# A change to a kernel

A Trainium2 kernel in raw Bass. Each change is traced through the code before it is run; then its result is given, and at the end why.

## The inputs

From the reference program:

~~~python
kernel_name = 'mk_flamingo_gated_d4_seqx_r8_c74a87'
~~~

The reference program's inputs, by name, type and shape:

~~~text
x: float32 [16, 128, 256]
ctx_2048: float32 [16, 128, 256]
mask_BxS2_bk0: bool [16, 128]
g_xattn: float32 [4]
g_ffn: float32 [4]
L0_xattn_decay: float32 []
L0_xattn_W_in: float32 [256, 256]
L0_xattn_b_in: float32 [256]
L0_xattn_W_out: float32 [256, 256]
L0_xattn_b_out: float32 [256]
L0_xattn_gamma: float32 [256]
L0_xattn_beta: float32 [256]
L0_ffn_weight: float32 [256, 256]
L0_ffn_scale_weight: float32 [256]
L0_ffn_bias: float32 [256]
L1_ffn_router_w: float32 [16, 256]
L1_ffn_w_gate: float32 [16, 256, 176]
L1_ffn_w_up: float32 [16, 256, 176]
L1_ffn_w_down: float32 [16, 176, 256]
L1_ffn_sh_gate: float32 [256, 704]
L1_ffn_sh_up: float32 [256, 704]
L1_ffn_sh_down: float32 [704, 256]
L1_ffn_sh_gate_w: float32 [256, 1]
L2_xattn_Wq: float32 [256, 256]
L2_xattn_Wk: float32 [256, 256]
L2_xattn_Wv: float32 [256, 256]
L2_ffn_wa: float32 [256, 16]
L2_ffn_rg: float32 [16, 256, 128]
L2_ffn_rgb: float32 [16, 128]
L2_ffn_rw1: float32 [16, 256, 128]
L2_ffn_rb1: float32 [16, 128]
L2_ffn_rw2: float32 [16, 128, 256]
L2_ffn_rb2: float32 [16, 256]
L2_ffn_sg: float32 [2, 256, 128]
L2_ffn_sgb: float32 [2, 128]
L2_ffn_sw1: float32 [2, 256, 128]
L2_ffn_sb1: float32 [2, 128]
L2_ffn_sw2: float32 [2, 128, 256]
L2_ffn_sb2: float32 [2, 256]
L3_xattn_gamma: float32 []
L3_ffn_gate_weight: float32 [16, 256]
L3_ffn_expert_bias: float32 [16]
L3_ffn_gate_proj: float32 [16, 128, 256]
L3_ffn_up_proj: float32 [16, 128, 256]
L3_ffn_down_proj: float32 [16, 256, 128]
L3_ffn_shared_gate: float32 [128, 256]
L3_ffn_shared_up: float32 [128, 256]
L3_ffn_shared_down: float32 [256, 128]
~~~

## The kernel

This version passes the check below. Parts that the changes do not touch are left out, as marked.

~~~python
import itertools
from contextlib import ExitStack
import concourse.bass as bass
from concourse import mybir
F32 = mybir.dt.float32
BF16 = mybir.dt.bfloat16
I32 = mybir.dt.int32
U8 = mybir.dt.uint8
ALU = mybir.AluOpType
ACT = mybir.ActivationFunctionType
AX = mybir.AxisListType
ds = bass.ds
P = 128
NB = 16
D = 256
C = D // P
NE = 16
W = D + 8
# ... lines 19 to 25 left out
ROUTED = -(-((4 * NB * P + NE * (P - 1)) // P) // 8) * 8
# ... lines 27 to 31 left out
class Chain:
    def __init__(self, eng, sem, base=0):
        self.eng, self.sem, self.base, self.n = eng, sem, base, 0
    def __call__(self, ins):
        ins.then_inc(self.sem, 1)
        self.n += 1
        self.eng.wait_ge(self.sem, self.base + self.n)
        return ins
def flat(ap):
    return ap.rearrange("p a b -> p (a b)")
# ... lines 42 to 83 left out
def _build(nc, io, top):
# ... lines 85 to 87 left out
    bank = [top.enter_context(nc.psum_tensor(f"bank{i}", [P, 512], F32)) for i in range(8)]
# ... lines 89 to 104 left out
    rows = sb("rows", [P, 2, 4, D])
# ... lines 106 to 110 left out
    small, at = {"mask": sb("mask", [P, NB, P], U8), "l2_b2": sb("l2_b2", [P, D])}, 0
# ... lines 112 to 124 left out
    turns_past = sb("turns_past", [P, 2, 4], I32)
# ... lines 126 to 132 left out
    slots_in, slots_out, bias_rows = io["slots_in"], io["slots_out"], io["bias_rows"]
# ... lines 134 to 138 left out
    ctxT_loaded, pack_loaded, late_loaded, rest_loaded = (
        top.enter_context(nc.semaphore(n)) for n in ("ctxT_loaded", "pack_loaded", "late_loaded", "rest_loaded"))
    moe_loaded = [top.enter_context(nc.semaphore(f"moe_loaded{i}")) for i in range(3)]
    out_stored = top.enter_context(nc.semaphore("out_stored"))
# ... lines 143 to 148 stand in the diff
    zero_runs = (30, 24, 12)
    def write_zeros(eng, stage):
        of_lane = slots_in.rearrange("(p r) d -> p (r d)", p=P).rearrange("p (k n) -> p k n", n=PIECE)
        nothing = gbias[:].bitcast(F32)[:, 0:PIECE].unsqueeze(1)
# ... lines 153 to 168 left out
    KV_SETUP, KV_LINEAR, KV_ATTENTION, KV_HEADS = range(0, 8), range(8, 10), range(10, 12), range(12, NB)
# ... lines 170 to 173 left out
    def kv_place(home):
        return (row_space[:, 4 * D:6 * D], row_space[:, 6 * D:8 * D], flat(small["l0_win"]), flat(small["l0_wout"]),
                flat(small["l0_w"]))[home]
    def kv_product(out, n):
        for c in range(C):
            last = nc.tensor.matmul(out[:].rearrange("p (s d) -> p s d", s=2), ctxT[:, n, c, :], w_kv[:, :, c, :],
                                    start=(c == 0), stop=(c == C - 1))
        last.then_inc(kv_done, 1)
    def kv_store(act, out, n):
        home = kv_home[n]
        act.wait_ge(kv_done, n + 1)
        if kv_uses(home, n):
            act.wait_ge(kv_stored[home], kv_uses(home, n))
        nc.scalar.copy(kv_place(home), out[:]).then_inc(kv_copied, 1)
        act.wait_ge(kv_copied, n + 1)
        act.dma_start(io["kv"][:, n, :], kv_place(home)).then_inc(kv_stored[home], 16)
# ... lines 190 to 194 left out
    def carver(layer=None):
        names = [k for k, _ in PACKED]
        begin, end = (sum(n for _, n in PACKED[:names.index(k)]) for k in ("l0_gamma", "l1_router"))
        space, at, limit = (pack, [begin], end) if layer == 1 else (weights, [18 * (C * 2 * 128 + D)], WEIGHTS)
# ... lines 199 to 216 left out
    def setup_and_decay(measure, root, stats_ready, rooted, zeroed):
        with ExitStack() as st:
            sem = lambda n: nc.alloc_semaphore(f"l0a_{n}")
            x_in = [sem(f"x_in{i}") for i in range(4)]
            ctx_in = [sem(f"ctx_in{i}") for i in range(4)]
            (cleared, gates_ready, own, cw_ready, based, beta_added, sums_done, sumT_ready, in_done, inT_ready,
             s_done, s_copied, spread, summed, g_ready, x_ready, w_ready) = (
                sem(n) for n in ("cleared", "gates", "own", "cw", "based", "beta", "sums", "sumT", "in", "inT",
# ... lines 225 to 252 left out
            def _(act):
# ... lines 254 to 267 left out
                nc.scalar.copy(summary, bank[1][0:NB, D:2 * D]).then_inc(s_copied, 1)
# ... lines 269 to 271 left out
            def _(pool):
# ... lines 273 to 275 left out
                pool.iota(numbers_i[:], pattern=[[1, ROUTED]], base=0, channel_multiplier=0).then_inc(cleared, 1)
                pool.iota(lanes_i[:], pattern=[[0, 4]], base=1, channel_multiplier=1).then_inc(cleared, 1)
                pool.iota(base_i[:], pattern=[[NB * P, NE]], base=1, channel_multiplier=0).then_inc(cleared, 1)
# ... lines 279 to 283 left out
                nc.gpsimd.affine_select(out=ident[:], in_=ident[:], compare_op=ALU.not_equal, fill=1.0, base=0,
                                        pattern=[[-1, P]], channel_multiplier=1).then_inc(cleared, 1)
# ... lines 286 to 418 left out
    def linear(measure, root, stats_ready, rooted, kept, blocked):
        with ExitStack() as st:
            sem = lambda n: nc.alloc_semaphore(f"l0f_{n}")
# ... lines 422 to 424 left out
            XT, Y = bank[0:2], bank[2:6]
# ... lines 426 to 444 left out
            def _(pe):
                def turn(b):
# ... lines 447 to 466 left out
            def _(act):
# ... lines 468 to 472 left out
                for b in range(NB):
# ... lines 474 to 476 left out
                    nc.scalar.copy(flat(xT[:, b % 2]), XT[b % 2][:, 0:D]).then_inc(xT_ready, 1)
# ... lines 478 to 499 left out
    def masked_attention(measure, root, stats_ready, rooted, kept, blocked):
        carve = carver(1)
        with ExitStack() as st:
            sem = lambda n: nc.alloc_semaphore(f"l1a_{n}")
            (normed, turned, xT_ready, s_ready, m_ready, shift_ready, exp_ready, e_turned, eT_ready, y_ready, own,
             factor_ready, added) = (sem(n) for n in ("normed", "turned", "xT", "s", "m", "shift", "exp", "et", "eT",
# ... lines 506 to 510 left out
            total = carve([P, 2])
            factor = carve([P, 4])
            bias_part = [carve([P, NE]).bitcast(BF16) for _ in range(3)]
            b_parted, b_own, b_out = (sem(n) for n in ("b_part", "b_own", "b_out"))
            block = st.enter_context(nc.Block())
            XT, S, ET, Y = bank[0:2], bank[2:4], bank[4:6], bank[6:8]
# ... lines 517 to 542 left out
            def _(pe):
                pe.wait_ge(ctxT_loaded, 16)
                def turn(b):
# ... lines 546 to 583 left out
            def _(act):
# ... lines 585 to 587 left out
                def copy_x(b):
# ... lines 589 to 591 left out
                    nc.scalar.copy(flat(xT[:, b % 2]), XT[b % 2][:, 0:D]).then_inc(xT_ready, 1)
                def exps(b):
# ... lines 594 to 597 left out
                    nc.scalar.activation(e[:, b % 2, :], score[:, b % 2, :], ACT.Exp, scale=-1.0,
                                         bias=shift[:, b % 2:b % 2 + 1],
                                         accum_out=total[:, b % 2:b % 2 + 1]).then_inc(exp_ready, 1)
# ... lines 601 to 610 left out
            def _(dve):
# ... lines 612 to 626 left out
                def invert(b):
                    nc.vector.reciprocal(factor[:, b % 4:b % 4 + 1], total[:, b % 2:b % 2 + 1]).then_inc(own, 1)
# ... lines 629 to 658 left out
    def many_heads(tiles, scattered):
        H, HD, G, W, N = 32, 8, 4, 32, 8
        ROOT_SCALE = 8192.0
        carve = carver()
        with ExitStack() as st:
            sem = lambda n: nc.alloc_semaphore(f"l2a_{n}")
            (normed, turned, xT_ready, p_ready, squared, sum_ready, root_ready, scaled, qk_turned, q_spread, k_ready,
             lg_ready, v_ready, s_ready, e_ready, pv_done, pvT_ready, turned_back, i_ready, o_ready, added, own,
             pool_own, tri_ready, sel_ready, cnt_copied, placed, route_own, mask_ready, row_added, var_ready, rstd_ready, mean_ready, l_ready, r_normed, cleared, counted) = (
                sem(n) for n in ("normed", "turned", "xT", "p", "sq", "sum", "root", "scaled", "qkt", "q", "k", "lg",
# ... lines 669 to 675 stand in the diff
            sq = flat(small["l0_win"])
            qk = small["l0_wout"]
            pvT = flat(small["l0_w"])
            mean = [carve([P, 2 * H]) for _ in range(2)]
# ... lines 680 to 683 left out
            rowmask = carve([P, 4])
            v = [carve([P, C, G * 4, W]) for _ in range(2)]
            e = carve([P, C * G, 4, P])
            inv = carve([P, H])
            o = carve([P, H, HD])
# ... lines 689 to 705 left out
            block = st.enter_context(nc.Block(no_gpsimd_drain=True))
            S, PV, PROJ, T = bank[0:4], bank[4], bank[5:7], bank[7]
            place = lambda c: slice(2 * HD * c, 2 * HD * c + HD)
            iterations = range(-6, NB + 3)
            def there(b):
                return 0 <= b < NB
            @block.sync
            def _(sp):
# ... lines 714 to 720 stand in the diff
                                         ).then_inc(kv_in[n % 4], 16)
                gu, dn, _, _, shared_dn = moe_views(2)
                gu, each = flat(gu.rearrange("p e c i -> p e (c i)")), C * 2 * MOE[2]["I"]
                sp.dma_start(gu[:, NB * each:], io["l2_gu"][:, NB * each:]).then_inc(moe_loaded[1], 16)
# ... lines 725 to 732 left out
            def _(pool):
                nc.gpsimd.memset(rowmask[:], 1.0).then_inc(mask_ready, 1)
                for i in range(2):
                    nc.gpsimd.memset(v[i][:], 0.0).then_inc(mask_ready, 1)
                pool.wait_ge(mask_ready, 3)
# ... lines 738 to 755 stand in the diff
                        pool.wait_ge(placed, 2)
                    pool.indirect_dma_start(out=slots_in, in_=xn_wide[:, t, :], in_offset=None,
                                            out_offset=bass.IndirectOffsetOnAxis(ap=row_in[:, t, i:i + 1], axis=0)
                                            ).then_inc(scattered, 16)
                sent = itertools.product(range(MIDDLE), range(2))
                def rstds(b):
                    pool.wait_ge(var_ready, b + 5)
                    nc.gpsimd.tensor_tensor(rr[:, b % 2, :], vv[:, b % 2, :], neg_half[:, 0:2],
                                            ALU.pow).then_inc(rstd_ready, 1)
                def roots(b):
# ... lines 766 to 769 left out
                    step(nc.gpsimd.tensor_scalar(y[:].bitcast(I32), m[:].bitcast(I32), -0.5, float(0x5f3759df),
                                                 ALU.mult, ALU.add))
                    for i, three in enumerate((3.0, 12.0, 768.0)):
# ... lines 773 to 778 left out
                    last.then_inc(root_ready, 1)
                    pool.wait_ge(root_ready, b + 1)
                for b in iterations:
                    if -4 <= b <= NB + 1:
# ... lines 783 to 788 stand in the diff
            def _(pe):
                def small_results_taken(b):
                    if there(b - 3):
                        pe.wait_ge(l_ready, b - 2)
# ... lines 793 to 801 left out
                def scores(b, c):
# ... lines 803 to 805 left out
                    for g in range(G):
                        rows = slice(32 * g, 32 * g + 32)
                        if N * b + G * c + g >= 4:
                            pe.wait_ge(e_ready, N * b + G * (c - 1) + g + 1)
                        nc.tensor.matmul(S[g][:], kT[b % 2][rows, c, :],
                                         qm[b % 2][rows, c].rearrange("p j q -> p (j q)"), start=True, stop=True,
                                         tile_position=(32 * g, 0)).then_inc(s_ready, 1)
                def values(b, c):
                    pe.wait_ge(e_ready, N * b + G * (c + 1))
# ... lines 815 to 818 left out
                    for g in range(G):
# ... lines 820 to 859 left out
                def count(b):
                    if b == count_in:
                        pe.wait_ge(l_ready, b - 2)
                        chosen = rt["sel"][:, 0:MIDDLE]
                        pe.wait_ge(tri_ready, 2)
                        pe.wait_ge(sel_ready, 1)
                        nc.tensor.matmul(T[:, D + NE:D + NE + n_counts], rt["before"], flat(chosen), start=True,
# ... lines 867 to 874 left out
                                                stop=(c == C - 1))
                    last.then_inc(lg_ready, 1)
                def project(b):
                    pe.wait_ge(xT_ready, b + 1)
# ... lines 879 to 887 stand in the diff
                        values(b - 1, 1)
                    if there(b + 1):
                        turn_qk(b + 1)
                    if there(b - 1):
# ... lines 892 to 895 left out
                        turn_x(b)
                    if there(b):
                        values(b, 0)
                    if there(b - 3):
# ... lines 900 to 905 stand in the diff
                def exps(b, c, g):
                    act.wait_ge(s_ready, N * b + G * c + g + 1)
                    if g == 0 and b:
                        act.wait_ge(pv_done, C * (b - 1) + c + 1)
                    nc.scalar.activation(e[:, G * c + g].rearrange("p j q -> p (j q)"), S[g][:], ACT.Exp,
                                         scale=HD ** -0.5 / ROOT_SCALE ** 2).then_inc(e_ready, 1)
                def copy_sums(b):
# ... lines 913 to 915 left out
                    nc.scalar.copy(pvT[:], PV[:]).then_inc(pvT_ready, 1)
                def copy_x(b):
# ... lines 918 to 922 left out
                    half = slice(0 if there(b + 3) else 1, 2 if there(b - 3) else 1)
                    nc.scalar.copy(xxT[:, half].rearrange("p i q -> p (i q)"),
                                   T[:, half.start * D:half.stop * D]).then_inc(xT_ready, 1)
                def copy_v(b):
                    if there(b + 1):
                        if b >= 1:
                            act.wait_ge(pv_done, C * b)
                        for c in range(C):
                            nc.scalar.copy(v[(b + 1) % 2][:, c, :, place(c)],
                                           kv[:, b + 1, 1, c * P:(c + 1) * P].rearrange("p (h d) -> p h d", d=HD)
# ... lines 933 to 935 left out
                        nc.scalar.activation(second_logits[:, b - 3, :], T[:, D:D + NE], ACT.Exp, scale=-1.0
                                             ).then_inc(l_ready, 1)
                def square(b):
                    if b:
# ... lines 940 to 953 stand in the diff
                            exps(b, *divmod(n, G))
                        if n == 1 and there(b - 1):
                            copy_sums(b - 1)
                        if n == 5 and (there(b + 3) or there(b - 3)):
                            copy_x(b)
                        if n == 7 and (there(b + 1) or there(b - 3)):
# ... lines 960 to 972 stand in the diff
                    else:
                        dve.wait_ge(row_added, 4 * b + i)
                    nc.vector.scalar_tensor_tensor(x[:, b, :], rows[:, b % 2, i, :], weight[:, b, i:i + 1],
                                                   x[:, b, :], ALU.mult, ALU.add).then_inc(row_added, 1)
                means = itertools.count(1)
# ... lines 978 to 994 left out
                def squares_sum(b):
# ... lines 996 to 998 left out
                    nc.vector.tensor_reduce(mean[b % 2][:], sq.rearrange("p (h d) -> p h d", d=HD), AX.X,
                                            ALU.add).then_inc(own, 1)
                def mean_of_squares(b):
                    m = mean[b % 2]
                    dve.wait_ge(own, b + 1)
                    nc.vector.tensor_scalar(m[:], m[:], 1.0 / HD, 1e-6, ALU.mult, ALU.add).then_inc(sum_ready, 1)
                def scale(b, i):
# ... lines 1006 to 1009 left out
                    raw = (PROJ[b % 2][:, 0:D], kv[:, b, 0, :])[i]
                    nc.vector.tensor_tensor(qk[:, i].rearrange("p (h d) -> p h d", h=H),
                                            raw.rearrange("p (h d) -> p h d", d=HD),
                                            rn[b % 2][:, i * H:(i + 1) * H].unsqueeze(2).broadcast_to([P, H, HD]),
# ... lines 1014 to 1019 stand in the diff
                                            T[:, 0:D].rearrange("p (c q) -> p c q", c=C).unsqueeze(2)
                                            .broadcast_to([P, C, 4, P]),
                                            rowmask[:].unsqueeze(1).unsqueeze(3).broadcast_to([P, C, 4, P]),
                                            ALU.mult).then_inc(q_spread, 1)
                    nc.vector.tensor_copy(flat(kT[b % 2]), T[:, D:2 * D]).then_inc(k_ready, 1)
                each = PV[:].rearrange("p (h w) -> p h w", w=2 * HD)
                def invert(b):
                    dve.wait_ge(turned_back, b + 1)
                    nc.vector.reciprocal(inv[:], each[:, :, HD]).then_inc(i_ready, 1)
                def divide(b):
                    dve.wait_ge(i_ready, b + 1)
                    nc.vector.tensor_tensor(o[:].rearrange("p (c k) d -> p k c d", c=C),
                                            each[:, :, 0:HD].rearrange("p (k c) d -> p k c d", c=C),
                                            inv[:].rearrange("p (k c) -> p k c", c=C).unsqueeze(3)
                                            .broadcast_to([P, 4 * G, C, HD]), ALU.mult).then_inc(o_ready, 1)
                def finish(b):
                    dve.wait_ge(o_ready, b + 1)
                    nc.vector.scalar_tensor_tensor(x[:, b, :], flat(o), tg_x[:, 2:3], x[:, b, :], ALU.mult,
# ... lines 1038 to 1055 left out
                def norms(b):
                    if -4 <= b <= NB + 1:
                        dve.wait_ge(rstd_ready, b + 5)
# ... lines 1059 to 1108 left out
    def channel_heads(rt, scattered):
        H, HD, L = 8, 16, D
        G, N, AHEAD, SB, TB = 4, 8, 14, 3, 3
        carve = carver()
        with ExitStack() as st:
            sem = lambda n: nc.alloc_semaphore(f"l3a_{n}")
            (factors, normed, k_ready, v_ready, s_ready, m_ready, m_turned, xm_ready, st_ready, e_ready, pv_done,
# ... lines 1116 to 1118 left out
             late_rooted) = (
                sem(n) for n in ("f", "normed", "k", "v", "s", "m", "mt", "xm", "st", "e", "pv", "pvc", "ot", "i", "o",
# ... lines 1121 to 1125 left out
            rows_in = [sem(f"rows{i}") for i in range(len(loads))]
            half = carve([P, 2])
# ... lines 1128 to 1152 left out
            block = st.enter_context(nc.Block(no_gpsimd_drain=True))
            S, ST, PV, T = bank[0:SB], bank[SB:SB + TB], bank[6], bank[7]
# ... lines 1155 to 1186 left out
            def _(sp):
                of_token = slots_out[0:NB * P * 4].rearrange("(t p i) d -> p t i d", p=P, i=4)
                for i, (t0, t1) in enumerate(loads):
                    sp.dma_start(pairs_of[:, t0:t1], of_token[:, t0:t1, 0:2, :]).then_inc(rows_in[i], 16)
# ... lines 1191 to 1193 left out
            def _(pool):
# ... lines 1195 to 1217 left out
                nc.gpsimd.memset(half[:], 1.0).then_inc(mask_ready, 1)
                nc.gpsimd.memset(minus[:], 0.0).then_inc(mask_ready, 1)
                for i in range(2):
                    nc.gpsimd.memset(v[i][:], 1.0).then_inc(mask_ready, 1)
                pool.wait_ge(mask_ready, 4)
                for g in range(G):
                    rows = slice(32 * g, 32 * g + 32)
                    nc.gpsimd.affine_select(out=half[rows], in_=half[rows], compare_op=ALU.is_ge, fill=0.0, base=0,
                                            pattern=[[-HD, 2]], channel_multiplier=1).then_inc(mask_ready, 1)
                    nc.gpsimd.affine_select(out=minus[rows], in_=minus[rows], compare_op=ALU.not_equal, fill=-1.0,
                                            base=-HD, pattern=[[HD, 2]], channel_multiplier=1).then_inc(mask_ready, 1)
                pool.wait_ge(mask_ready, 4 + 2 * G)
                for g in range(G):
                    rows = slice(32 * g, 32 * g + 32)
                    nc.gpsimd.affine_select(out=half[rows], in_=half[rows], compare_op=ALU.is_ge, fill=0.0,
                                            base=HD - 1, pattern=[[HD, 2]], channel_multiplier=-1
# ... lines 1234 to 1241 left out
                for i in range(2):
                    sign = 1 - 2 * i
                    nc.gpsimd.affine_select(out=rt["order"][:, i], in_=rt["order"][:, i], compare_op=ALU.is_gt, fill=0.0,
                                            base=0, pattern=[[sign, 4], [-sign, 4]], channel_multiplier=0
# ... lines 1246 to 1293 left out
            def _(pe):
# ... lines 1295 to 1315 left out
                    nc.tensor.matmul(T[:, L + NE:L + NE + n], rt["before"][:], flat(chosen), start=True, stop=True)
# ... lines 1317 to 1356 left out
                def pair(t):
# ... lines 1358 to 1376 left out
                    for j in range(2):
                        for bs, ns in queries:
                            qh, g = divmod(ns, G)
                            rows = slice(32 * g, 32 * g + 32)
# ... lines 1381 to 1385 left out
                        for b, n in keys:
                            c, g = divmod(n, G)
                            rows = slice(32 * g, 32 * g + 32)
# ... lines 1389 to 1399 left out
                for q in range(4):
                    for g in range(G):
                        rows = slice(32 * g, 32 * g + 32)
# ... lines 1403 to 1628 left out
        rt = {name: carve(shape) for name, shape in (
            ("scores", [P, 2 * NB * PAD]), ("row", [P, 2, NB]), ("sel", [P, NB, NE]), ("acc", [P, NE * NB]),
            ("go_on", [P, NE * NB]), ("tiles", [P, 3, NE]), ("before", [P, P]))}
# ... lines 1632 to 1688 left out
    def choose(layer, dve, step, rt, t0, t1, sel_ready):
        k, n, sl = MOE[layer]["k"], t1 - t0, slice(t0, t1)
        prob, rep = rt["prob"], rt["rep"]
        for i in range(t0, t1):
            nc.vector.max(best[:, i, :], prob[:, i, 0:NE]).then_inc(step.sem, 1)
# ... lines 1694 to 1696 left out
        dve.wait_ge(step.sem, step.base + step.n)
        step(nc.vector.memset(best[:, sl, k:8], FILL))
        for i in range(t0, t1):
            nc.vector.match_replace(rep[:, i, :], best[:, i, :], prob[:, i, :], TAKEN).then_inc(step.sem, 1)
# ... lines 1701 to 1703 left out
        dve.wait_ge(step.sem, step.base + step.n)
# ... lines 1705 to 1707 left out
    def share_out(layer, step, rt, t0, t1):
        n, sl = t1 - t0, slice(t0, t1)
        total, w = rt["row"][:, 0, sl], comb[:, sl, 0:NE]
# ... lines 1711 to 1723 left out
    def place_tokens(layer, dve, step, rt, t0, t1, counted, PRE, CNT, placed):
# ... lines 1725 to 1727 left out
        base = rt["tiles"][:, 2, :]
        step(nc.vector.memset(go_on, 1.0))
        step(nc.vector.memset(go_on[:, :, 0:1], 0.0))
        if t0 == 0:
            step(nc.vector.tensor_copy(base, expert_base[:]))
        dve.wait_ge(*counted)
        step(nc.vector.tensor_tensor_scan(flat(acc), flat(go_on), flat(CNT), 0.0, ALU.mult, ALU.add))
        step(nc.vector.tensor_tensor(slot[:, sl], PRE, base.unsqueeze(1).broadcast_to([P, n, NE]), ALU.add))
        step(nc.vector.tensor_tensor(base, base, acc[:, :, n - 1], ALU.add))
# ... lines 1737 to 1741 left out
        for t in range(t0, t1):
            nc.vector.max(best[:, t, :], slot[:, t, :]).then_inc(step.sem, 1)
# ... lines 1744 to 1746 left out
        dve.wait_ge(step.sem, step.base + step.n)
# ... lines 1748 to 1750 left out
    def rank_experts(layer, dve, step, rt):
        routed = shape_of(layer)[1]
        count, cum, spare = (rt["tiles"][:, i, :] for i in range(3))
        go_on = rt["go_on"].rearrange("p (e t) -> p e t", e=NE)
        step(nc.vector.tensor_tensor(cum, spare, expert_base[:], ALU.subtract))
        step(nc.vector.tensor_scalar(cum, cum, 1.0 / P, None, ALU.mult))
        step(nc.vector.tensor_tensor(go_on, cum.unsqueeze(2).broadcast_to([P, NE, NB]),
                                     numbers[:, 0:NB].unsqueeze(1).broadcast_to([P, NE, NB]), ALU.is_gt))
        yield
        step(nc.vector.tensor_reduce(count, go_on, AX.X, ALU.add))
# ... lines 1761 to 1776 stand in the diff
                                     ident[0:NE, 0:NE].unsqueeze(1).broadcast_to([NE, 2, NE]), ALU.mult))
        step(nc.vector.tensor_reduce(column, own_column, AX.X, ALU.add))
        step(nc.vector.tensor_scalar(past[:, 0, 0:routed], numbers[0:NE, 0:routed], column[:, 0:1], None, ALU.is_ge))
        step(nc.vector.tensor_scalar(past[:, 1, 0:routed], numbers[0:NE, 0:routed], column[:, 0:1], column[:, 1:2],
                                     ALU.is_ge, ALU.mult))
    def ranks_of(rt):
        big = rt["scores"][0:NE, :]
        at = 2 * NE
        return (big[:, 0:at].rearrange("p (i e) -> p i e", i=2), big[:, at:at + 2],
                big[:, at + 2:at + 2 + 2 * ROUTED].rearrange("p (i n) -> p i n", i=2))
    def list_tiles(layer, dve, step, rt, LIST):
        routed = shape_of(layer)[1]
        mine, owner = own_slot[:, 0:routed], rt["owner"][:, 0:routed]
        step(nc.vector.tensor_scalar(owner[0:1], LIST[0:1, 0, 0:routed], NE - 1.0, None, ALU.min))
        step(nc.vector.tensor_tensor(mine, numbers[:, 0:routed], LIST[:, 1, 0:routed], ALU.add))
        step(nc.vector.tensor_scalar(mine, mine, NE * NB - 1.0, None, ALU.min))
        yield
        step(nc.vector.tensor_copy(tile_expert[:, 0:routed], owner[0:1]))
        step(nc.vector.tensor_copy(tile_block[:, 0:routed], mine[0:1]))
        step(nc.vector.tensor_scalar(mine, mine, float(P), lanes[:, layer:layer + 1], ALU.mult, ALU.add))
# ... lines 1797 to 1804 left out
    def shape_of(layer):
        m = MOE[layer]
        routed = (m["k"] * NB * P + NE * (P - 1)) // P
        return m["k"], routed
    def make_before(pool, rt, tri_ready):
        nc.gpsimd.memset(rt["before"][:], 1.0).then_inc(tri_ready, 1)
        pool.wait_ge(tri_ready, 1)
        nc.gpsimd.affine_select(out=rt["before"][:], in_=rt["before"][:], compare_op=ALU.is_gt, fill=0.0, base=0,
                                pattern=[[1, P]], channel_multiplier=-1).then_inc(tri_ready, 1)
    def mixture(layer, rt, carve, t0, scattered, late=0):
        m = MOE[layer]
        I, parts = m["I"], m["parts"]
        k, total = shape_of(layer)
        gu_w, dn_w, kp, shared_gu, shared_dn = moe_views(layer)
        func = ACT.Gelu if layer == 2 else ACT.Silu
        U = 4 if layer == 1 else 8
        turns = total // U - 1
        fronted = layer > 1
        R = 17 if layer == 1 else 16
        router = small[f"l{layer}_router"]
        with ExitStack() as st:
            sem = lambda n: nc.alloc_semaphore(f"m{layer}_{n}")
            (turned, xT_ready, gu_ready, sg_ready, h_ready, h_turned, hT_ready, y_ready, y_copied) = (
                sem(n) for n in ("turned", "xT", "gu", "sg", "h", "ht", "hT", "y", "yc"))
            loaded = [sem(f"loaded{i}") for i in range(U)]
            stored = [sem(f"stored{i}") for i in range(U)]
            picked, totalled, places = (sem(n) for n in ("picked", "totalled", "places"))
            ranked, listed = sem("ranked"), sem("listed")
            list_at = {1: 43, 2: 11, 3: 6}[layer]
            LIST = bank[6][:, 0:2 * ROUTED].rearrange("p (i n) -> p i n", i=2)
            route_own, sel_ready, counted, tri_ready, placed, tiles_listed = (
                sem(n) for n in ("r_own", "sel", "counted", "tri", "placed", "tiles"))
            normed, f_turned, f_xT, l_ready, taken, to_act, act_done, marked = (
                None if fronted else sem(n)
                for n in ("normed", "f_turned", "f_xT", "l", "taken", "ta", "act", "marked"))
            (sh_turned, sh_xT, sh_gu, sh_gated, sh_h, sh_used, sh_added, sh_based) = (
                sem(n) for n in ("s_turned", "s_xT", "s_gu", "s_gated", "s_h", "s_used", "s_added", "s_based"))
# ... lines 1842 to 1848 left out
            block = st.enter_context(nc.Block(no_gpsimd_drain=True))
            GU, HT, Y, XT = bank[0:2], bank[2:4], bank[4:6], bank[6:8]
# ... lines 1851 to 1853 left out
            if layer == 3:
                row_home = (weights[:, 0:NB * D].rearrange("p (t d) -> p t d", t=NB), xn,
                            ctxT[:].rearrange("p t c q -> p t (c q)"), ctx[:])
                of_token = slots_out[0:NB * P * 4].rearrange("(t p i) d -> p t i d", p=P, i=4)
                last_in = [sem(f"last_in{i}") for i in range(4)]
                early_in = [None] + [sem(f"early_in{i}") for i in range(1, 4)]
                added, diag_ready, mixed, scaled, pooled = (
                    sem(n) for n in ("added", "diag", "mixed", "scaled", "pooled"))
# ... lines 1862 to 1886 left out
            staged = None if fronted else sem("staged")
# ... lines 1888 to 1896 left out
            ahead = NB // 2
# ... lines 1898 to 1901 left out
            class Tile:
# ... lines 1903 to 1910 left out
                def count_dma(self, plus=1):
                    turn = (self.c // U + plus) * 16
# ... lines 1913 to 1929 left out
            def _(pool):
# ... lines 1931 to 1946 left out
                for n in range(total):
                    pool.wait_ge(y_copied, n + 3)
                    pool.wait_ge(places, n + 1)
                    pool.indirect_dma_start(out=slots_out, in_=y[:, n % U, :], in_offset=None,
                                            out_offset=bass.IndirectOffsetOnAxis(ap=y_rows[:, n % U:n % U + 1], axis=0)
                                            ).then_inc(stored[n % U], 16)
                if layer == 3 and POOLED:
                    pool.wait_ge(sh_added, NB)
                    for at, t in enumerate(POOLED):
# ... lines 1956 to 1962 left out
            def _(sp):
# ... lines 1964 to 1969 left out
                def load(n):
                    sp.reg_load(held, n.of(tile_block))
                    at = sp.snap(held, min_val=0, max_val=NE * NB - 1)
                    if n.j is not None or n.c >= U:
                        sp.wait_ge(turned, n.count(1 - U))
                        sp.wait_ge(picked, n.count(1 - U))
                    sp.dma_start(xg[n.c % U], blocks[:, ds(at, 1)]).then_inc(loaded[n.c % U], 16)
                sp.wait_ge(tiles_listed, 1)
                sp.wait_ge(scattered, 16 * NB * k)
                for c in range(U):
                    load(Tile(c))
                with sp.Fori(0, turns) as j:
                    for c in range(U, 2 * U):
# ... lines 1983 to 1988 stand in the diff
                                       for half, top in enumerate((-(-total // U), total // U)))
                        for u in range(U):
                            sp.wait_ge(stored[u], past if u < total % U else short)
                        if i:
                            sp.dma_start(row_home[i], of_token[:, :, i, :]).then_inc(early_in[i], 16)
                        else:
                            for q in range(4):
                                few = slice(4 * q, 4 * q + 4)
                                sp.dma_start(row_home[0][:, few], of_token[:, few, 0, :]).then_inc(last_in[q], 16)
# ... lines 1998 to 2003 left out
                    for u in range(U):
                        sp.wait_ge(stored[u], -(-(total - u) // U) * 16)
                    sp.wait_ge(out_stored, 16 * len(STORES))
            @block.tensor
            def _(pe):
                def route_turn(b):
                    pe.wait_ge(normed, b + 1)
                    if b > ahead:
                        pe.wait_ge(taken, b)
                    elif 2 <= b < ahead:
# ... lines 2014 to 2026 left out
                if not fronted:
# ... lines 2028 to 2032 left out
                    pe.wait_ge(taken, ahead)
# ... lines 2034 to 2071 left out
                def shared_down(n, j=None):
                    p, i = chunks[n]
                    pe.wait_ge(sh_h, n + 1 if j is None else j * pieces + (n + 1))
                    for u in range(2):
# ... lines 2076 to 2081 left out
                        else:
                            rows = slice(u * rest, (u + 1) * rest)
# ... lines 2084 to 2087 left out
                def count(g):
                    if layer < 3:
                        pe.wait_ge(tri_ready, 2)
# ... lines 2091 to 2094 left out
                    nc.tensor.matmul(PRE[g].rearrange("p t e -> p (t e)"), rt["before"][:], flat(chosen), start=True,
                                     stop=True)
# ... lines 2097 to 2134 left out
                def turn_x(n):
                    pe.wait_ge(loaded[n.c % U], n.count_dma())
# ... lines 2137 to 2162 left out
                def step(n):
                    if n.there():
                        turn_x(n)
                    if (n - 1).there():
                        gate_up(n - 1, expert(n - 1))
                    if n.there():
                        fetch_expert(n)
                    if (n - 2).there():
                        turn_h(n - 2)
                    if (n - 3).there():
                        down(n - 3, expert(n - 3))
# ... lines 2174 to 2183 left out
            def _(act):
                lg = rt["lg"]
                def front_copy(b):
                    act.wait_ge(f_turned, b + 1)
                    if b >= 2:
                        act.wait_ge(l_ready, b - 1 if b < ahead else b)
                    nc.scalar.copy(flat(front_x(b)), front_T(b)[:, 0:D]).then_inc(f_xT, 1)
# ... lines 2191 to 2246 left out
                def step(n):
                    for part, n in ((copy_x, n), (route_gate, n - 1), (copy_h, n - 2)):
                        if n.there():
                            part(n)
# ... lines 2251 to 2450 left out
    def front():
        with nc.cleanup_on_exit():
            measured, rooted, mean_own, stats_ready = (
                nc.alloc_semaphore(n) for n in ("measured", "rooted", "mean_own", "stats_ready"))
            blocked = row_space.rearrange("p (t m) -> p t m", t=NB)
            half = lambda i: slice(8 * (i % 2), 8 * (i % 2) + 8)
# ... lines 2457 to 2481 left out
def kernel(**inputs):
# ... lines 2483 to 2486 left out
    def rows(a):
# ... lines 2488 to 2536 left out
    for name, a in arrays.items():
        a = np.ascontiguousarray(a)
        sent[f"in_{name}"] = a
        io[name] = nc.dram_tensor(f"in_{name}", a.shape, mybir.dt.from_np(a.dtype), kind="ExternalInput").ap()
    io["out"] = nc.dram_tensor("out_x", [P, NB, D], F32, kind="ExternalOutput").ap()
    io["slots_in"] = nc.dram_tensor("slots_in", [NE * NB * P, W], F32, kind="Internal").ap()
    io["slots_out"] = nc.dram_tensor("slots_out", [ROUTED * P, D], F32, kind="Internal").ap()
    io["kv"] = nc.dram_tensor("kv", [P, NB, 2 * D], F32, kind="Internal").ap()
    io["bias_rows"] = nc.dram_tensor("bias_rows", [3, NE * 2 * P], BF16, kind="Internal").ap()
# ... lines 2546 to 2548 left out
~~~

## The check

Each version is built for the chip and then run in the instruction-level simulator with its race detector on. The run must end, and the outputs must be finite and agree with the reference within bounds. A version can fail by a data race, a semaphore race, a deadlock, NaN or inf, wrong values, a read of memory that it has not written, or a refusal by the build. The simulator fills memory that was never written with NaN and refuses most reads of bytes that still belong to an earlier tile.

## Change 1, to the kernel above

~~~diff
--- before.py
+++ after.py
@@ -143,6 +143,7 @@
     zeroed = top.enter_context(nc.semaphore("zeroed"))
     gbias_cleared, gbias_loaded, bias_raw_loaded = (
         top.enter_context(nc.semaphore(n)) for n in ("gbias_cleared", "gbias_loaded", "bias_raw_loaded"))
+    first_rows = [top.enter_context(nc.semaphore(f"first_rows{u}")) for u in range(2)]
     kv_done, kv_copied = (top.enter_context(nc.semaphore(n)) for n in ("kv_done", "kv_copied"))
     kv_stored = [top.enter_context(nc.semaphore(f"kv_stored{i}")) for i in range(5)]
     PIECE, PIECES = 1024, NE * NB * W // 1024
@@ -669,7 +670,7 @@
                                  "v", "s", "e", "pv", "pvT", "back", "i", "o", "added", "own", "pown", "tri", "sel",
                                  "cntc", "placed", "rown", "mk", "rowadd",
                                  "var", "rstd", "mean", "lready", "rnormed", "clr", "counted"))
-            ready = [sem(f"ready{u}") for u in range(2)]
+            ready = first_rows
             kv_in = [sem(f"kv_in{i}") for i in range(4)]
             kv = weights[:, 0:NB * 2 * D].rearrange("p (t s d) -> p t s d", t=NB, s=2)
             of_token = slots_out[0:NB * P * 4].rearrange("(t p i) d -> p t i d", p=P, i=4)
@@ -714,7 +715,7 @@
                 for b in range(NB):
                     if b >= 2:
                         sp.wait_ge(row_added, 4 * (b - 1))
-                    sp.dma_start(rows[:, b % 2], of_token[:, b]).then_inc(ready[b % 2], 16)
+                        sp.dma_start(rows[:, b % 2], of_token[:, b]).then_inc(ready[b % 2], 16)
                     for n in ((), (0, 1), ())[b] if b < 3 else (b - 1,):
                         if n < KV_HEADS.start:
                             sp.dma_start(kv[:, n], io["kv"][:, n, :].rearrange("p (s d) -> p s d", s=2)
@@ -738,18 +739,18 @@
                 for i in range(2):
                     for c in range(C):
                         nc.gpsimd.memset(v[i][:, c, :, 2 * HD * c + HD], 1.0).then_inc(mask_ready, 1)
-                pool.wait_ge(mask_ready, 7)
-                for g in range(G):
-                    rm = rowmask[32 * g:32 * g + 32]
-                    nc.gpsimd.affine_select(out=rm, in_=rm, compare_op=ALU.is_ge, fill=0.0, base=0,
-                                            pattern=[[-HD, 4]], channel_multiplier=1).then_inc(mask_ready, 1)
-                pool.wait_ge(mask_ready, 11)
-                for g in range(G):
-                    rm = rowmask[32 * g:32 * g + 32]
-                    nc.gpsimd.affine_select(out=rm, in_=rm, compare_op=ALU.is_ge, fill=0.0, base=HD - 1,
-                                            pattern=[[HD, 4]], channel_multiplier=-1).then_inc(mask_ready, 1)
-                pool.wait_ge(mask_ready, 15)
-                make_before(pool, rt, tri_ready)
+                def bound_mask():
+                    pool.wait_ge(mask_ready, 7)
+                    for g in range(G):
+                        rm = rowmask[32 * g:32 * g + 32]
+                        nc.gpsimd.affine_select(out=rm, in_=rm, compare_op=ALU.is_ge, fill=0.0, base=0,
+                                                pattern=[[-HD, 4]], channel_multiplier=1).then_inc(mask_ready, 1)
+                    pool.wait_ge(mask_ready, 11)
+                    for g in range(G):
+                        rm = rowmask[32 * g:32 * g + 32]
+                        nc.gpsimd.affine_select(out=rm, in_=rm, compare_op=ALU.is_ge, fill=0.0, base=HD - 1,
+                                                pattern=[[HD, 4]], channel_multiplier=-1).then_inc(mask_ready, 1)
+                    pool.wait_ge(mask_ready, 15)
                 step = Chain(pool, pool_own)
                 def scatter(t, i):
                     if (t, i) == (0, 0):
@@ -783,6 +784,10 @@
                         rstds(b)
                     if there(b + 2):
                         roots(b + 2)
+                    if b == -4:
+                        pool.wait_ge(rstd_ready, 1)
+                        bound_mask()
+                        make_before(pool, rt, tri_ready)
                     for t, i in itertools.islice(sent, scatter_in.get(b, 0)):
                         scatter(t, i)
             @block.tensor
@@ -879,9 +884,12 @@
                     if b >= 2:
                         pe.wait_ge(scaled, 2 * (b - 2) + 1)
                     product(PROJ[b % 2][:, 0:D], xT[:, 0], "l2_wq").then_inc(p_ready, 1)
-                for n in KV_HEADS:
+                ahead = iter(KV_HEADS)
+                for n in itertools.islice(ahead, 2):
                     kv_product(S[n % 4], n)
                 for b in iterations:
+                    if b == 0:
+                        pe.wait_ge(kv_copied, NB)
                     if there(b):
                         scores(b, 0)
                     if there(b - 1):
@@ -900,6 +908,8 @@
                         route_logits(b)
                     if there(b + 3):
                         project(b + 3)
+                        for n in itertools.islice(ahead, 1):
+                            kv_product(S[n % 4], n)
                     count(b)
             @block.scalar
             def _(act):
@@ -940,14 +950,18 @@
                         act.wait_ge(sum_ready, b)
                     if b < KV_HEADS.start:
                         act.wait_ge(kv_in[b % 4], 16 * (b // 4 + 1))
+                    else:
+                        act.wait_ge(kv_copied, NB)
                     nc.scalar.activation(sq[:, D:2 * D], kv[:, b, 0, :], ACT.Square).then_inc(squared, 1)
                     act.wait_ge(p_ready, b + 1)
                     nc.scalar.activation(sq[:, 0:D], PROJ[b % 2][:, 0:D], ACT.Square).then_inc(squared, 1)
-                for n in KV_HEADS:
-                    act.wait_ge(kv_done, n + 1)
-                    nc.scalar.copy(flat(kv[:, n]), S[n % 4][:]).then_inc(kv_copied, 1)
+                ahead = iter(KV_HEADS)
+                def copy_ahead(most):
+                    for n in itertools.islice(ahead, most):
+                        act.wait_ge(kv_done, n + 1)
+                        nc.scalar.copy(flat(kv[:, n]), S[n % 4][:]).then_inc(kv_copied, 1)
+                copy_ahead(2)
                 act.wait_ge(mask_ready, 7)
-                act.wait_ge(kv_copied, NB)
                 for b in iterations:
                     for n in range(N):
                         if there(b):
@@ -960,13 +974,13 @@
                             copy_v(b)
                     if there(b + 3):
                         square(b + 3)
+                        copy_ahead(1)
             @block.vector
             def _(dve):
                 nc.vector.memset(mv[:], 1.0).then_inc(cleared, 1)
                 nc.vector.memset(rt["prob"], FILL).then_inc(cleared, 1)
                 nc.vector.memset(best[:], FILL).then_inc(cleared, 1)
                 dve.wait_ge(cleared, 3)
-                dve.wait_ge(mask_ready, 15)
                 def add_row(b, i):
                     if i == 0:
                         dve.wait_ge(ready[b % 2], 16 * (b // 2 + 1))
@@ -1014,6 +1028,8 @@
                                             ALU.mult).then_inc(scaled, 1)
                 def spread(b):
                     dve.wait_ge(qk_turned, b + 1)
+                    if b == 0:
+                        dve.wait_ge(mask_ready, 15)
                     if b >= 2:
                         dve.wait_ge(s_ready, N * (b - 1))
                     nc.vector.tensor_tensor(qm[b % 2][:],
@@ -1761,16 +1777,17 @@
         step(nc.vector.tensor_tensor_scan(cum, ones[:, 0:NE], count, 0.0, ALU.mult, ALU.add))
         step(nc.vector.tensor_scalar(spare, count, -1.0, float(NB), ALU.mult, ALU.add))
         yield
-        if layer == 3:
-            turns = -(-routed // 8)
+        if layer != 2:
+            turn = 4 if layer == 1 else 8
+            turns = -(-routed // turn)
             begun = rt["go_on"][:, 0:4 * turns].rearrange("p (e j) -> p e j", j=turns)
             need = rt["go_on"][:, 4 * turns:4 * turns + 4]
-            step(nc.vector.tensor_scalar(need, cum[:, NE - 4:NE], 1.0 / 8, None, ALU.mult))
+            step(nc.vector.tensor_scalar(need, cum[:, NE - 4:NE], 1.0 / turn, None, ALU.mult))
             step(nc.vector.tensor_tensor(begun, need.unsqueeze(2).broadcast_to([P, 4, turns]),
                                          numbers[:, 0:turns].unsqueeze(1).broadcast_to([P, 4, turns]), ALU.is_gt))
             step(nc.vector.tensor_reduce(need, begun, AX.X, ALU.add))
             nc.vector.tensor_scalar(turns_past[:, 0, :], need, 16.0, None, ALU.mult)
-            step(nc.vector.tensor_scalar(turns_past[:, 1, :], need, float(routed // 8), 16.0, ALU.min, ALU.mult))
+            step(nc.vector.tensor_scalar(turns_past[:, 1, :], need, float(routed // turn), 16.0, ALU.min, ALU.mult))
             yield
         own_column, column, past = ranks_of(rt)
         step(nc.vector.tensor_tensor(own_column, rt["tiles"][0:NE, 1:3, :],
@@ -1983,6 +2000,14 @@
                         load(Tile(c, j))
                 for c in range(U * (turns + 1), total):
                     load(Tile(c))
+                if layer == 1:
+                    past, short = (sp.value_load(turns_past[0:1, half, 3:4], min_val=16 * k * NB // U, max_val=16 * top)
+                                   for half, top in enumerate((-(-total // U), total // U)))
+                    for u in range(U):
+                        sp.wait_ge(stored[u], past if u < total % U else short)
+                    of_rows = slots_out[0:NB * P * 4].rearrange("(t p i) d -> p t i d", p=P, i=4)
+                    for b in range(2):
+                        sp.dma_start(rows[:, b], of_rows[:, b]).then_inc(first_rows[b], 16)
                 if layer == 3:
                     for i in (3, 2, 1, 0):
                         past, short = (sp.value_load(turns_past[0:1, half, 3 - i:4 - i], min_val=32, max_val=16 * top)
~~~

### Trace

1. The hunks in order.
 - Two top-level semaphores `first_rows0/1`.
 - `ready = first_rows` in `many_heads`.
 - The sync queue there loads `rows[:, b % 2]` only for b >= 2.
 - The Pool `rowmask` selects and `make_before` move to iteration -4.
 - TensorE issues two `kv_product`s up front, the rest after `project`, and waits `kv_copied` NB at b == 0.
 - ScalarE copies two up front, the rest after `square`; the `kv_copied` wait moves into `square` for b >= 12.
 - VectorE's wait `mask_ready` 15 moves into `spread(0)`.
 - `rank_experts` fills `turns_past` for layer 1 too, with divisor 4 and one more yield.
 - The layer 1 mixture's sync queue loads `rows[:, 0:2]`, incrementing `first_rows`.

2. Do the `first_rows` counts match their waits? `add_row` waits `ready[b % 2]` at `16 * (b // 2 + 1)`. For b = 0 and 1 that is 16, given by the layer 1 DMAs. For b = 2 it is 32, given by the load issued after `row_added` 4. For b = 15 it is 128: one load from layer 1 plus b = 3, 5, ..., 15, eight in all. Each next increment on one semaphore is issued after `row_added` shows the previous value was consumed, so no two loads share it in flight. Being top-level, the semaphores are not among the mixture's own.

3. Does layer 1 wait for every row it reads? `add_row` consumes four rows per token and `ROUTED` uses 4, so k = 4: routed = (8192 + 2032) // 128 = 79. U = 4, `turns` = 18 in the mixture, and 79 % 4 = 3. Tile n increments `stored[n % 4]`. All real tiles lie below `cum[NE-1]`, and column 3 of `cum[:, NE - 4:NE]` is that entry. With cum = 70: need = 17.5, `begun` counts j = 0..17, giving 18, so past = 288. Every u has its tiles up to n = 71 stored by then.

4. Can the wait exceed what `stored` reaches? Tiles per u are 20, 20, 20, 19. At cum = 79, need = 19.75 counts to 20, past = 320 for u < 3, and short = min(20, 19) * 16 = 304 for u = 3. Both are reached. The lower bound 16 * 4 * 16 // 4 = 256 fits cum >= 64, where need = 16; the upper bounds are 320 and 304. Pool stores all 79 tiles regardless of sync once the loads are issued, and the new waits follow the last load, so no circle forms.

5. Sizes in `rank_experts`: `turns` = 20, so `begun` takes columns 0:80 and `need` 80:84 of `go_on`, which has 256. `count` was already reduced from `go_on` and the chain waits after each step. 1/4 is exact. The first `turns_past` write has no increment, but the following VectorE write is stepped, and VectorE's queue is strict FIFO; the in-order finish of two like writes is what that leans on. Their bytes differ. `turns_past[0:1, half, 3:4]` is read after `tiles_listed`, signalled after the listing.

6. Does the added yield upset the caller? The consumers of `rank_experts` in the layer 1 mixture are left out, and `list_at` stays at 43. A caller that iterates to exhaustion closes it; a caller tied to fixed turns could shift ranking past TensorE's listing. The printed generator already yields a layer-dependent number of times (layer 3 against 2), which suits a caller that drains it, but the line is not visible. This stays open without a failure shown.

7. Who else holds `rows` during layer 1? `kv_place` puts homes 0 and 1 in `row_space[:, 4 * D:8 * D]`, and `blocked` splits `row_space` into 16 parts of a width; the definition is left out, but 8 * D = 16 * 128 fits `rows` exactly. If they alias, kv stores must have finished reading. KV_ATTENTION ends at 11, before the mixture. The sync body in `many_heads` reads `io["kv"]` with no `kv_stored` wait printed, beginning with the `for b` loop, so those DMAs must be waited for earlier, before that block. Whether the wait also precedes the mixture's sync tail is not printed. The new DMA also stands behind `scattered`, 16 * NB * k, hence behind all routing of layer 1.

8. The DRAM side: indirect stores of tiles past cum still run while the rows are read. Do they hit rows below 8192? The lines making `y_rows` are left out; layer 3 reads `of_token[:, few, 0, :]` under the same kind of wait, with column 3 for i = 0, so the same address discipline is in force. For b >= 2, the loads of `many_heads` are unchanged. `of_rows[:, b]` is [P, 4, D], matching `rows[:, b]`. The printed `rows = slice(...)` in the mixture is local to `shared_down`.

9. Pool move. `mask_ready`: 1 + 2 + 4 = 7 memsets, then 4 + 4 selects, 15. ScalarE waits only 7. At b = -4 `rstds` needs `var_ready` 1, from VectorE. Would the former VectorE wait for 15 close a circle? It is gone from the head of that queue, and `spread(0)` runs much later, after `qk_turned` 1. That is the only printed reader of `rowmask`. TensorE waits `tri_ready` 2 itself before `before`, and `scatter` follows `placed`.

10. TensorE and ScalarE interleave. Up front: n = 12, 13 into S[0], S[1]; ScalarE waits 13, 14. At b = -3: `project(0)`, then product 14 into S[2]; ScalarE runs `square(0)` waiting `p_ready` 1, then copies at `kv_done` 15. At b = -2: product 15 into S[3] and `kv_done` 16. Neither product waits on ScalarE. At b = 0 TensorE waits 16, which ScalarE reaches at the end of its b = -2 turn, needing only `sum_ready` 1 and `p_ready` 2. `scores(0, 0)` then overwrites drained banks 0:4.

11. PSUM in b = -3..-1: PROJ is banks 5 and 6, T bank 7, PV bank 4, S banks 0 to 3; products 14 and 15 touch banks 2 and 3 alone, each starting with `start=(c == 0)`. As the Trainium skill states, collisions are per bank and quadrant, and copies from one S bank never meet a write to it.

12. Readers of kv blocks 12..15: `square(12)` at b = 9 waits `kv_copied` NB. `copy_v(11)` reads kv[12] at b = 11, later on the same queue. VectorE's `scale(12)` follows `squared` and the root chain. `w_kv` and `ctxT` must live until b = -2; they already serve from setup to the start of this block, and no printed write of it touches them.

13. Weighing. Everything printed closes. The riskiest new access is the layer 1 DMA into `rows`: its source closes by `sp.wait_ge(stored[u], past if u < total % U else short)` and its readers by `dve.wait_ge(ready[b % 2], 16 * (b // 2 + 1))`. Two items rest on lines left out: the extra yield and the earlier users of `row_space`. The forecast is a pass, with a race over `rows` or a hang by the shifted ranking as the remaining risks.

Verdict before the run: it passes the check (chance of passing: 73 in 100).

### Result

The version passed the check.

## Why change 1 passed

A near version failed with a data race:

~~~text
RaceCondition: Serialization hazard (Pool instruction with Q7 core 2 reading SBUF partitions 32-47 then Pool instruction with Q7 core 0 reading SBUF partitions 32-47): the earlier instruction is Pool instruction #256 and engine Pool is only synchronized with Pool instructions through #255 when the current instruction issues; two Q7 cores both reading, or both writing, the same 16 SBUF partitions at the same time can corrupt data and hang the Pool engine (seen on trn2 hardware). Make the Pool engine wait for the earlier instruction's completion before it issues the current one.
Earlier instruction:
[cut]
~~~

From that version to this one:

~~~diff
--- before.py
+++ after.py
@@ -786,4 +786,5 @@
                         roots(b + 2)
                     if b == -4:
+                        pool.wait_ge(rstd_ready, 1)
                         bound_mask()
                         make_before(pool, rt, tri_ready)
~~~

The riskiest place is the move of `bound_mask()` to just after `rstds(b)` at `b == -4`. `rstds` runs `nc.gpsimd.tensor_tensor` over all 128 partitions from partition 0, so core 2 reads partitions 32-47. The select for g = 1 works on `rowmask[32 * g:32 * g + 32]`. Cores are counted from the operand's start partition, so there core 0 reads 32-47. `pool.wait_ge(mask_ready, 7)` inside `bound_mask` covers only the memsets.

The near version lacked exactly `pool.wait_ge(rstd_ready, 1)`. Its message names core 2, then core 0, both reading 32-47. The message is cut before it names the two instructions. The one added line waits for `rstds(-4)`, and core 0 on 32-47 needs an operand that starts at partition 32, so the pair is `rstds(-4)` and the g = 1 select. `rstds(-4)` makes the first `rstd_ready` increment, so 1 means it has finished; `roots(b + 2)` is skipped at b = -4.

The deciding rule, that two Q7 cores must not both read the same 16 partitions unordered, comes from the message. The Trainium skill adds that consecutive Pool instructions are no barrier between cores. In the earlier kernel the selects stood before the iterations, behind the memset wait, so no `rstds` preceded them. Between the two select loops `mask_ready` 11, and before `make_before` 15, keep the order.

The trace in hindsight. The forecast was right, but no step tested the hazard that the near run shows. Steps 1 and 9 leave out the added `pool.wait_ge(rstd_ready, 1)`, and step 9 checks counts, a circle and the readers on other engines, but not the order of Pool's own cores.

Step 9, "the only printed reader of `rowmask`": the selects read it too, `in_=rm`. Step 10, "Neither product waits on ScalarE": product 14 stands behind `project(0)`, whose `pe.wait_ge(xT_ready, b + 1)` ScalarE meets. Step 10, "needing only `sum_ready` 1 and `p_ready` 2": `square(1)` also waits `kv_in[1]` at 16, and the last copy waits `kv_done` 16.

Steps 6, 7, 8 and 12 rested on left-out lines, though step 13 counts only two such items. The pass settles, for the simulator, the extra yield, the reuse of `rows` and the early row read; the chip is not run.

To carry over. When Pool instructions on slices starting at partition 32, 64 or 96 are moved behind a Pool instruction on all partitions, recount the Q7 cores from each start partition and look for a wait or an explicit drain on Pool that covers the earlier instruction.
